# A change to a kernel

A Trainium2 kernel in Tile for eight cores. Each change is traced through the code before it is run; then its result is given, and at the end why.

## The inputs

From the reference program:

~~~python
kernel_name = 'mk_prb_d1_jaxref_r8_77c25b'
~~~

The reference program's inputs, by name, type and shape, before any split over the cores:

~~~text
L0_attn_source: bfloat16 [32, 256, 128]
L0_attn_Wq: bfloat16 [16, 128, 64]
L0_attn_bq: bfloat16 [16, 64]
L0_attn_Wk: bfloat16 [16, 128, 64]
L0_attn_bk: bfloat16 [16, 64]
L0_attn_Wv: bfloat16 [16, 128, 64]
L0_attn_bv: bfloat16 [16, 64]
L0_attn_Wc: bfloat16 [1024, 128]
L0_attn_bc: bfloat16 [128]
L0_ffn_gate_w: bfloat16 [8, 128]
L0_ffn_gate_b: bfloat16 [8]
L0_ffn_w1: bfloat16 [8, 256, 128]
L0_ffn_b1: bfloat16 [8, 256]
L0_ffn_w3: bfloat16 [8, 256, 128]
L0_ffn_b3: bfloat16 [8, 256]
L0_ffn_w2: bfloat16 [8, 128, 128]
L0_ffn_b2: bfloat16 [8, 128]
L0_ffn_sw1: bfloat16 [256, 128]
L0_ffn_sb1: bfloat16 [256]
L0_ffn_sw3: bfloat16 [256, 128]
L0_ffn_sb3: bfloat16 [256]
L0_ffn_sw2: bfloat16 [128, 128]
L0_ffn_sb2: bfloat16 [128]
~~~

## The kernel

This version passes the check below. Lines that stand in the diff are not repeated here, as marked.

~~~python
from concourse import bass, mybir
# ... lines 2 to 7 stand in the diff
A = mybir.ActivationFunctionType
Op = mybir.AluOpType
AX = mybir.AxisListType
ET = mybir.EngineType
# ... lines 12 to 17 stand in the diff
    phys_of = {}
    for phys in range(NODE):
        phys_of[PhysicalAddress.from_phys(phys).to_logical()] = phys
    return phys_of
def kernel(tc, ins, outs):
    nc = tc.nc
    PE, DVE, ACT, POOL, SP = nc.tensor, nc.vector, nc.scalar, nc.gpsimd, nc.sync
    g = {k.replace("L0_attn_", "").replace("L0_ffn_", "f_"): v for k, v in ins.items()}
    out = outs[0]
    with (
        tc.sbuf_pool(name="const", bufs=1) as cp,
        tc.sbuf_pool(name="work", bufs=3) as wp,
        tc.psum_pool(name="accp", bufs=1) as ap_,
        tc.psum_pool(name="ps", bufs=6) as pp,
        tc.tile_pool(name="dram", bufs=1, space=bass.MemoryType.DRAM) as dp,
# ... lines 33 to 67 stand in the diff
        for nm in ("w1", "w3"):
            W = cp.tile([128, 9, 2, 128], BF, name=nm + "n")
            SP.dma_start(out=W[:, 0:8], in_=g["f_" + nm][:, :, :].rearrange("e (f two) d -> f e two d", two=2))
            SP.dma_start(out=W[:, 8], in_=g["f_s" + nm][:, :].rearrange("(f two) d -> f two d", two=2))
            b = cp.tile([128, 9, 2], BF, name=nm + "b")
            bn = nm.replace("w", "b")
            with nc.allow_non_contiguous_dma(reason="small"):
                SP.dma_start(out=b[:, 0:8], in_=g["f_" + bn][:, :].rearrange("e (f two) -> f e two", two=2))
                SP.dma_start(out=b[:, 8], in_=g["f_s" + bn][:].rearrange("(f two) -> f two", two=2))
            wn[nm] = (W, b)
        w2n = cp.tile([128, 9, 128], BF, name="w2n")
        SP.dma_start(out=w2n[:, 0:8], in_=g["f_w2"][:, :, :].rearrange("e d f -> d e f"))
        SP.dma_start(out=w2n[:, 8], in_=g["f_sw2"][:, :])
        brow = cp.tile([10, 128], BF, name="brow")
        SP.dma_start(out=brow[0:8], in_=g["f_b2"][:, :])
        SP.dma_start(out=brow[8:9], in_=g["bc"][:].unsqueeze(0))
        SP.dma_start(out=brow[9:10], in_=g["f_sb2"][:].unsqueeze(0))
        I128 = cp.tile([128, 128], BF, name="I128")
# ... lines 86 to 91 stand in the diff
        L2 = cp.tile([128, 2, 64], BF, name="L2")
        POOL.memset(M2[:], 0.0)
        POOL.memset(L1[:], 0.0)
        POOL.memset(L2[:], 0.0)
        for hh in (0, 64):
            h = slice(hh, hh + 64)
            POOL.affine_select(out=M2[h], in_=M2[h], pattern=[[1, 2], [2, 32]], base=0, channel_multiplier=-1,
                               compare_op=Op.is_ge, fill=-1e30)
            POOL.affine_select(out=L1[h], in_=L1[h], pattern=[[1, 2], [2, 64]], base=0, channel_multiplier=-1,
                               compare_op=Op.not_equal, fill=1.0)
            POOL.affine_select(out=L2[h], in_=L2[h], pattern=[[1, 2], [2, 64]], base=-64, channel_multiplier=-1,
                               compare_op=Op.not_equal, fill=1.0)
        POOL.tensor_copy(M1[:], M2[:])
        for hh in (0, 64):
            POOL.memset(M1[hh:hh + 1], -1e30)
            POOL.memset(L1[hh:hh + 1, :, 0:32], 0.0)
            POOL.memset(L1[hh:hh + 1, :, 32:64], 1.0)
        for _ in range(12):
            PE.matmul(ps()[:], lhsT=warm[:, 0:128], rhs=warm[:], start=True, stop=True)
        ioi = cp.tile([128, NH], I32, name="ioi")
        ioh = cp.tile([128, 128], BF, name="ioh")
        io = cp.tile([128, 24], F32, name="io")
        U = cp.tile([128, 128], BF, name="U")
        tri = cp.tile([128, 8, 8], F32, name="tri")
        H8 = cp.tile([128, 8], F32, name="H8")
        Self = cp.tile([128, 128], F32, name="Self")
        pcol = cp.tile([128, 1], I32, name="pcol")
        pf = cp.tile([128, 1], F32, name="pf")
        def dispatch_consts():
            POOL.iota(ioi[:], pattern=[[1, NH]], base=0, channel_multiplier=0)
            POOL.tensor_copy(io[:], ioi[:, 0:24])
            POOL.tensor_copy(ioh[:], ioi[:, 0:128])
            POOL.memset(U[:], 1.0)
            POOL.affine_select(out=U[:], in_=U[:], pattern=[[1, 128]], base=0, channel_multiplier=-1, compare_op=Op.is_gt, fill=0.0)
            POOL.memset(tri[:], 1.0)
            POOL.affine_select(out=tri[:], in_=tri[:], pattern=[[1, 8], [-1, 8]], base=0, channel_multiplier=0, compare_op=Op.is_gt, fill=0.0)
            POOL.memset(H8[:], 1.0)
            POOL.affine_select(out=H8[:], in_=H8[:], pattern=[[-16, 8]], base=0, channel_multiplier=1, compare_op=Op.is_ge, fill=0.0)
# ... lines 130 to 135 stand in the diff
            pmf = cp.tile([128, 1], F32, name="pmf")
            DVE.tensor_copy(pmf[:], pm[:])
            DVE.tensor_scalar(Self[:].rearrange("p (r l) -> p r l", l=16), io[:, 0:16].unsqueeze(1).to_broadcast([128, 8, 16]),
                              pmf[:], None, Op.is_equal)
        acc = ap_.tile([128, 8, 128], F32, name="acc")
        st = cp.tile([128, 8, 6], F32, name="st")
        mv = cp.tile([128, 8, 2], F32, name="mv")
        rstd = cp.tile([128, 8], F32, name="rstd")
        Xt = X[:].rearrange("p b i d -> p (b i) d")
        xnA = cp.tile([128, 8, 128], BF, name="xnA")
        cw = cp.tile([128, 8, 10], BF, name="cw")
        cwT = cp.tile([10, 8, 128], BF, name="cwT")
# ... lines 148 to 153 stand in the diff
            return ap.to_broadcast([128, 8, 8])
        def gate():
            gT = cp.tile([128, 9], BF, name="gT")
            xT = cp.tile([128, 8, 128], BF, name="xT")
            pt = ps(BF)
            for t in range(8):
                PE.transpose(pt[:, t * 128:(t + 1) * 128], Xt[:, t], I128[:])
            ACT.copy(xT[:].rearrange("d t p -> d (t p)"), pt[:])
            pt = ps(BF)
            PE.transpose(pt[:, 0:8], gwn[:], I128[0:8, 0:8])
            DVE.memset(gT[:, 8:9], 1.0)
            DVE.tensor_copy(gT[:, 0:8], pt[:, 0:8])
            pg = acc[:, 0:2].rearrange("p t d -> p (t d)")
            for t in range(8):
                PE.matmul(pg[:, t * 9:(t + 1) * 9], lhsT=xT[:, t], rhs=gT[:], start=True, stop=True)
            PE.matmul(pg[:, 128:136], lhsT=warm[:, 0:128], rhs=gT[:, 0:8], start=True, stop=True)
            yield
            lg = cp.tile([128, 8, 8], F32, name="lg")
            csum = cp.tile([128, 8], F32, name="csum")
            DVE.tensor_copy(csum[:], pg[:, 128:136])
            mc = cp.tile([128, 8, 8], F32, name="mc")
            DVE.tensor_tensor(mc[:], bc8(mv[:, :, 0:1]), bc8(csum[:].unsqueeze(1)), Op.mult)
            DVE.tensor_tensor(lg[:], pg[:, 0:72].rearrange("p (t e) -> p t e", e=9)[:, :, 0:8], mc[:], Op.subtract)
            DVE.tensor_tensor(lg[:], lg[:], bc8(rstd[:].unsqueeze(2)), Op.mult)
            m8 = cp.tile([128, 8], F32, name="m8")
            DVE.reduce_max(m8[:], lg[:], axis=AX.X)
            DVE.tensor_tensor(lg[:], lg[:], bc8(m8[:].unsqueeze(2)), Op.subtract)
            ex = cp.tile([128, 8, 8], F32, name="ex")
            ACT.activation(ex[:], lg[:], A.Exp)
            yield
            s8 = cp.tile([128, 8], F32, name="s8")
            DVE.reduce_sum(s8[:], ex[:], axis=AX.X)
            DVE.reciprocal(s8[:], s8[:])
            DVE.tensor_tensor(ex[:], ex[:], bc8(s8[:].unsqueeze(2)), Op.mult)
            bia = cp.tile([128, 8, 8], F32, name="bia")
            DVE.tensor_tensor(bia[:], ex[:], bc8(gbB[:].unsqueeze(1)), Op.add)
            top = cp.tile([128, 8, 8], F32, name="top")
            ti = cp.tile([128, 8, 8], U32, name="ti")
            for t in range(8):
                DVE.max(top[:, t], bia[:, t])
            for t in range(8):
                DVE.max_index(ti[:, t], top[:, t], bia[:, t])
            tf = cp.tile([128, 8, 2], F32, name="tf")
            DVE.tensor_copy(tf[:], ti[:, :, 0:2])
            oh = cp.tile([128, 2, 8, 8], F32, name="oh")
            for c in range(2):
                DVE.tensor_tensor(oh[:, c], bc8(tf[:, :, c:c + 1]), bc8(io[:, 0:8].unsqueeze(1)), Op.is_equal)
            mkb = cp.tile([128, 9, 8], BF, name="mkb")
            DVE.memset(mkb[:, 8], 0.0)
            DVE.tensor_tensor(mkb[:, 0:8], oh[:, 0], oh[:, 1], Op.add)
            yield
            pk = ps()
            PE.matmul(pk[:, 0:72], lhsT=U[:], rhs=mkb[:].rearrange("p t e -> p (t e)"), start=True, stop=False)
            for d in range(1, 9):
                PE.matmul(pk[:, 8 * d:72], lhsT=warm[:, 0:128], rhs=mkb[:, 0:9 - d].rearrange("p t e -> p (t e)"), start=False, stop=(d == 8))
            tmp = cp.tile([128, 2, 8, 8], F32, name="tmp")
            cwc = cp.tile([128, 2, 8], F32, name="cwc")
            exB = ex[:].unsqueeze(1).to_broadcast([128, 2, 8, 8])
            DVE.tensor_tensor(tmp[:], oh[:], exB, Op.mult)
            DVE.reduce_sum(cwc[:], tmp[:], axis=AX.X)
            DVE.memset(cw[:], 1.0)
            DVE.tensor_tensor(cw[:, :, 0:8], ex[:], mkb[:, 0:8], Op.mult)
            pkS = cp.tile([128, 72], F32, name="pkS")
            DVE.tensor_copy(pkS[:], pk[:, 0:72])
            nbi = cp.tile([128, 8], I32, name="nbi")
            DVE.tensor_scalar(nbi[:], pkS[:, 64:72], 127.0, None, Op.add)
            DVE.tensor_scalar(nbi[:], nbi[:], 7, None, Op.logical_shift_right)
            nbf = cp.tile([128, 8], F32, name="nbf")
            DVE.tensor_copy(nbf[:], nbi[:])
            t88 = cp.tile([128, 8, 8], F32, name="t88")
            base = cp.tile([128, 8], F32, name="base")
            DVE.tensor_tensor(t88[:], tri[:], bc8(nbf[:].unsqueeze(1)), Op.mult)
            DVE.reduce_sum(base[:], t88[:], axis=AX.X)
            incl = cp.tile([128, 8], F32, name="incl")
            DVE.tensor_tensor(incl[:], base[:], nbf[:], Op.add)
            bcmp = cp.tile([1, 24, 8], F32, name="bcmp")
            DVE.tensor_tensor(bcmp[:], incl[0:1].unsqueeze(1).to_broadcast([1, 24, 8]), io[0:1].unsqueeze(2).to_broadcast([1, 24, 8]), Op.is_le)
            bef = cp.tile([1, 24], F32, name="bef")
            DVE.reduce_sum(bef[:], bcmp[:], axis=AX.X)
            DVE.tensor_scalar(blk[:], bef[:], 7.0, None, Op.min)
            base128 = cp.tile([128, 8], F32, name="base128")
            DVE.tensor_scalar(base128[:], base[:], 128.0, None, Op.mult)
            pos = cp.tile([128, 8, 8], F32, name="pos")
            DVE.tensor_tensor(pos[:], pkS[:, 0:64].rearrange("p (t e) -> p t e", e=8), bc8(base128[:].unsqueeze(1)), Op.add)
            DVE.tensor_tensor(tmp[:], oh[:], pos[:].unsqueeze(1).to_broadcast([128, 2, 8, 8]), Op.mult)
            slot = cp.tile([128, 2, 8], F32, name="slot")
            DVE.reduce_sum(slot[:], tmp[:], axis=AX.X)
            si = cp.tile([128, 2, 16], I32, name="si")
            sif = si[:].rearrange("p a x -> p (a x)")
            DVE.tensor_copy(sif[:, 0:16], slot[:].rearrange("p c t -> p (c t)"))
            DVE.tensor_scalar(sif[:, 16:32], sif[:, 0:16], 7, None, Op.logical_shift_right)
            DVE.tensor_scalar(sif[:, 0:16], sif[:, 0:16], 127, None, Op.bitwise_and)
            lohi = cp.tile([128, 2, 16], BF, name="lohi")
            DVE.tensor_copy(lohi[:], si[:])
            LO = cp.tile([128, 16, 128], BF, name="LO")
            VAL = cp.tile([128, 16, 4, 24], BF, name="VAL")
            for q in range(2):
                DVE.tensor_tensor(LO[:, 8 * q:8 * q + 8], lohi[:, 0, 8 * q:8 * q + 8].unsqueeze(2).to_broadcast([128, 8, 128]),
                                  ioh[:].unsqueeze(1).to_broadcast([128, 8, 128]), Op.is_equal)
            one = VAL[:, :, 2]
            DVE.tensor_tensor(one, lohi[:, 1].unsqueeze(2).to_broadcast([128, 16, 24]), io[:].unsqueeze(1).to_broadcast([128, 16, 24]), Op.is_equal)
            DVE.tensor_scalar(VAL[:, :, 0], one, pf[:], None, Op.mult)
            DVE.tensor_tensor(VAL[:, :, 1], one, io[:, 0:16].unsqueeze(2).to_broadcast([128, 16, 24]), Op.mult)
            DVE.tensor_tensor(VAL[:, :, 3], one, cwc[:].rearrange("p c t -> p (c t)").unsqueeze(2).to_broadcast([128, 16, 24]), Op.mult)
            yield
            pi = ps()
            for q in range(16):
                PE.matmul(pi[:, 0:96], lhsT=LO[:, q], rhs=VAL[:, q].rearrange("p v b -> p (v b)"), start=(q == 0), stop=(q == 15))
            DVE.tensor_copy(tab[:].rearrange("p v b -> p (v b)"), pi[:, 0:96])
            sel_const()
            v1i = cp.tile([128, 24], I32, name="v1i")
            DVE.tensor_copy(v1i[:], tab[:, 1])
# ... lines 266 to 272 stand in the diff
            yield
            pj = ps()
            PE.matmul(pj[:, 0:NH], lhsT=Self[:], rhs=R8[:].rearrange("p x h -> p (x h)"), start=True, stop=True)
            DVE.tensor_copy(tokidx[:], pj[:, 0:NH])
            rowf = cp.tile([128, 24], F32, name="rowf")
            DVE.scalar_tensor_tensor(rowf[:], tab[:, 0], 16.0, tab[:, 1], Op.mult, Op.add)
            inv = cp.tile([128, 24], F32, name="inv")
            DVE.tensor_scalar(inv[:], tab[:, 2], -4096.0, 4096.0, Op.mult, Op.add)
            DVE.tensor_tensor(rowu[:], rowf[:], inv[:], Op.add)
            for q in range(3):
                POOL.indirect_copy(xs[:, 1008 * q:1008 * q + 1020], xnA[:].rearrange("d t p -> d (t p)"), tokidx[:, 63 * q:63 * q + 64],
                                   i_know_this_is_slow=True)
            yield
            pt = ps(BF)
            for t in range(8):
                PE.transpose(pt[0:10, t * 128:(t + 1) * 128], cw[:, t], I128[:])
            DVE.tensor_copy(cwT[:].rearrange("e t p -> e (t p)"), pt[0:10])
            yield
# ... lines 291 to 351 stand in the diff
                w //= 2
                t = wp.tile([128, n, w], F32, name="tr%d" % w)
                POOL.tensor_tensor(t[:], cur[:, :, 0:w], cur[:, :, w:2 * w], Op.add)
                cur = t[:]
            pend.append((dst, cur))
        pend = []
        def scores_0(p):
            E0 = wp.tile([128, 2, 4, 256], BF, name="E0", bufs=2)
# ... lines 360 to 367 stand in the diff
                                       accum_out=sums[:, p, 2 * hb + k, 0, h:h + 1])
        def scores_1(p):
# ... lines 370 to 377 stand in the diff
        def recips(p):
            while pend:
                dst, cur = pend.pop(0)
                DVE.reduce_sum(dst, cur, axis=AX.X)
            DVE.reciprocal(rec[:, p], sums[:, p])
        Vs = {}
        def values(p):
            V = wp.tile([128, 4, 2, 2, 64], BF, name="V")
            Vs[p] = V
            for hb in range(2):
                t = ps()
                for b in range(2):
                    for kt in range(2):
                        o = (2 * b + kt) * 128
                        PE.matmul(t[:, o:o + 128], lhsT=xnJ[:, 2 * hb + b, kt].rearrange("d i q -> d (i q)"),
                                  rhs=Wt["Wv"][:, 2 * p:2 * p + 2], start=True, stop=True)
                DVE.tensor_tensor(V[:, 2 * hb:2 * hb + 2].rearrange("k b t h d -> k (b t h) d"), t[:].rearrange("k (x d) -> k x d", d=64),
                                  rec[:, p, 2 * hb:2 * hb + 2].rearrange("k b t h -> k (b t h)").unsqueeze(2).to_broadcast([128, 8, 64]), Op.mult)
        def av(p):
            E0, E1 = Es[p]
            HT = wp.tile([128, 4, 2, 128], BF, name="HT", bufs=2)
            HTs[p] = HT
            for hb in range(2):
# ... lines 401 to 418 stand in the diff
                    PE.matmul(acc[:, 2 * b + i], lhsT=HTs[p][:, b, i], rhs=Wc[:, p], start=False, stop=False, skip_group_check=True)
        wT = cp.tile([128, 9, 5, 128], BF, name="wT")
        def prep_sub(k, e0, e1):
            W, b = wn[("w1", "w3")[k]]
            Wv_ = W[:, e0:e1].rearrange("f e two d -> f (e two) d")
            n = 2 * (e1 - e0)
            POOL.tensor_tensor(Wv_[:, :, 0:127], Wv_[:, :, 0:127], Wv_[:, :, 127:128].to_broadcast([128, n, 127]), Op.subtract)
            POOL.tensor_copy(Wv_[:, :, 127], b[:, e0:e1].rearrange("f e two -> f (e two)"))
        def prep_tr(e):
            pt = ps(BF)
            for k in range(2):
                PE.transpose(pt[:, k * 128:(k + 1) * 128], wn["w1"][0][:, e, k], I128[:])
                PE.transpose(pt[:, (2 + k) * 128:(3 + k) * 128], wn["w3"][0][:, e, k], I128[:])
            PE.transpose(pt[:, 512:640], w2n[:, e], I128[:])
            ACT.copy(wT[:, e].rearrange("d k f -> d (k f)"), pt[:, 0:640])
        Wb = cp.tile([128, NB, 5, 128], BF, name="Wb")
        def wload_blocks():
            for b in range(NB):
                e = nc.values_load(blk[0:1, b:b + 1], engines=[ET.SP], min_val=0, max_val=7)
                SP.dma_start(out=Wb[:, b].unsqueeze(1), in_=wT[:, bass.ds(e, 1)])
        xnPf = xnA[:].rearrange("d t p -> d (t p)")
# ... lines 440 to 497 stand in the diff
                                            in_offset=None, bounds_check=2047, oob_is_err=False)
# ... lines 499 to 534 stand in the diff
                scores_0(p + 1)
            if p == 0:
                next(gt)
# ... lines 538 to 588 stand in the diff
                for arm in tc.SwitchCoreId(ENG, n=128):
                    rank = arm.logical % 8
                    to = PhysicalAddress.from_phys(phys_of[arm.logical - rank], node_id=arm.node_id_4)
                    m = fab.reachable_engines(arm.pa.rid, int(arm.pa.se_id), to.rid, int(to.se_id))
                    n_eng = bin(m).count("1")
                    if rank == 0:
                        if c == 1:
                            cc.wait_entry_barrier(synchronizes=[R[:]])
                            for k in range(2):
                                cc.wait_inc(cc.sems[k], 3 * 16 + 4 * 8, acquire=[R[:]])
                            for r in range(1, 8):
                                SP.dma_start(out=out[4 * r:4 * r + 4].rearrange("b (p i) d -> p b i d", i=2),
                                             in_=R[:, r].rearrange("p (b i d) -> p b i d", b=4, i=2))
                            SP.dma_start(out=out[0:4].rearrange("b (p i) d -> p b i d", i=2),
                                         in_=Y[:].rearrange("p (b i d) -> p b i d", b=4, i=2))
                    else:
                        assert n_eng == (16 if rank < 4 else 8)
# ... lines 606 to 611 stand in the diff
~~~

## The check

Each version is built for the chip and then run in the instruction-level simulator with its race detector on. The run must end, and the outputs must be finite and agree with the reference within bounds. A version can fail by a data race, a semaphore race, a deadlock, NaN or inf, wrong values, a read of memory that it has not written, or a refusal by the build. The simulator fills memory that was never written with NaN and refuses most reads of bytes that still belong to an earlier tile. Tile gives a tile its slot at its first write; tiles of one tag take their slots in the order in which the code first writes them, while other ready work may be reordered; a deadlock over slots is found when the kernel is built.

## Change 1, to the kernel above

~~~diff
--- before.py
+++ after.py
@@ -2,6 +2,7 @@
 from concourse.libnrt import PhysicalAddress, fabric_of
 F32 = mybir.dt.float32
 BF = mybir.dt.bfloat16
+I16 = mybir.dt.int16
 I32 = mybir.dt.int32
 U32 = mybir.dt.uint32
 U16 = mybir.dt.uint16
@@ -12,6 +13,7 @@
 NODE = 128
 NB = 23
 NH = 192
+NS = 4
 def input_shard_spec():
     return {"L0_attn_source": (("core_a", "core_b", "hbm"), None, None)}
 def _targets():
@@ -33,35 +35,39 @@
     ):
         def ps(dt=F32):
             return pp.tile([128, 512 if dt == F32 else 1024], dt, name="ps", tag="ps")
-        region = tc.manual_schedule(engines={ET.Pool})
+        region = tc.manual_schedule(engines={ET.PE, ET.Activation, ET.Pool})
         region.__enter__()
         epst = cp.tile([128, 1], F32, name="epst")
         DVE.memset(epst[:], 1e-5)
         scr = cp.tile([128, 1], F32, name="scr")
+        sd = cp.tile([128, 8], F32, name="sd")
+        ACT.activation(scr[:], epst[:], A.Sqrt)
         warm = cp.tile([128, 512], BF, name="warm")
         DVE.memset(warm[:], 1.0)
         X = cp.tile([128, 4, 2, 128], BF, name="X")
         Xsrc = g["source"][:, :, :].rearrange("b (p i) d -> p b i d", i=2)
-        Wt = {w: cp.tile([128, 16, 64], BF, name=w + "s") for w in ("Wq", "Wk", "Wv")}
-        bkn = cp.tile([8, 128], BF, name="bkn")
+        Wr = {w: cp.tile([128, 16, 64], BF, name=w + "r") for w in ("Wk", "Wq", "Wv")}
+        Wt = {w: cp.tile([128, 16, 64], BF, name=w + "t") for w in ("Wk", "Wq", "Wv")}
+        br = {}
+        def wload(w, hh):
+            SP.dma_start(out=Wr[w][:, 8 * hh:8 * hh + 8], in_=g[w][8 * hh:8 * hh + 8].rearrange("h d k -> d h k"))
+        def bload(w):
+            br[w] = cp.tile([1, 16, 64], BF, name="b" + w)
+            ACT.dma_start(out=br[w][:], in_=g["b" + w[1]][:, :].unsqueeze(0))
         SP.dma_start(out=X[:, 0:2], in_=Xsrc[:, 0:2])
         ACT.dma_start(out=X[:, 2:4], in_=Xsrc[:, 2:4])
+        wload("Wk", 0)
+        bload("Wk")
+        wload("Wq", 0)
         gwn = cp.tile([8, 128], BF, name="gwn")
         ACT.dma_start(out=gwn[:], in_=g["f_gate_w"][:, :])
         gbB = cp.tile([128, 8], BF, name="gbB")
         ACT.dma_start(out=gbB[:], in_=g["f_gate_b"][:].partition_broadcast(128))
-        ACT.activation(scr[:], epst[:], A.Sqrt)
-        def wload(w, hh):
-            SP.dma_start(out=Wt[w][:, 8 * hh:8 * hh + 8], in_=g[w][8 * hh:8 * hh + 8].rearrange("h d k -> d h k"))
-        wload("Wk", 0)
-        wload("Wq", 0)
-        SP.dma_start(out=bkn[:], in_=g["bk"][:, :].rearrange("(p a) k -> p (a k)", a=2))
-        SP.dma_start(out=Wt["Wv"][0:127], in_=g["Wv"][:, 0:127, :].rearrange("h d k -> d h k"))
-        SP.dma_start(out=Wt["Wv"][127:128], in_=g["bv"][:, :].unsqueeze(0))
-        WvB = cp.tile([128, 16, 64], BF, name="WvB")
-        SP.dma_start(out=WvB[:], in_=g["Wv"][:, 127, :].partition_broadcast(128))
+        bload("Wv")
+        wload("Wv", 0)
         wload("Wk", 1)
         wload("Wq", 1)
+        wload("Wv", 1)
         Wc = cp.tile([128, 8, 128], BF, name="Wcs")
         SP.dma_start(out=Wc[:], in_=g["Wc"][:, :].rearrange("(p q) d -> q p d", q=128))
         wn = {}
@@ -86,6 +92,12 @@
         POOL.memset(I128[:], 1.0)
         POOL.affine_select(out=I128[:], in_=I128[:], pattern=[[1, 128]], base=0, channel_multiplier=-1,
                            compare_op=Op.is_equal, fill=0.0)
+        Wd = cp.tile([128, 128], BF, name="Wd")
+        POOL.affine_select(out=Wd[:], in_=I128[:], pattern=[[0, 128]], base=127, channel_multiplier=-1, compare_op=Op.is_gt, fill=-1.0)
+        POOL.memset(Wd[:, 127:128], 0.0)
+        e127 = cp.tile([1, 128], BF, name="e127")
+        POOL.memset(e127[:], 0.0)
+        POOL.memset(e127[:, 127:128], 1.0)
         M1 = cp.tile([128, 2, 32], BF, name="M1")
         M2 = cp.tile([128, 2, 32], BF, name="M2")
         L1 = cp.tile([128, 2, 64], BF, name="L1")
@@ -130,6 +142,10 @@
             POOL.affine_select(out=H8[:], in_=H8[:], pattern=[[16, 8]], base=15, channel_multiplier=-1, compare_op=Op.is_ge, fill=0.0)
             POOL.iota(pcol[:], pattern=[[0, 1]], base=0, channel_multiplier=1)
             POOL.tensor_copy(pf[:], pcol[:])
+        iot = cp.tile([128, 1024], I16, name="iot")
+        zero = cp.tile([128, 256], BF, name="zero")
+        def late_consts():
+            POOL.iota(iot[:], pattern=[[1, 1024]], base=0, channel_multiplier=0)
         def sel_const():
             pm = cp.tile([128, 1], I32, name="pm")
             DVE.tensor_scalar(pm[:], pcol[:], 15, None, Op.bitwise_and)
@@ -148,6 +164,7 @@
         blk = cp.tile([1, 24], I32, name="blk")
         tokidx = cp.tile([128, NH], U16, name="tokidx")
         xs = cp.tile([128, 16 * NH], BF, name="xs")
+        tok = cp.tile([128, 24], F32, name="tok")
         tab = cp.tile([128, 4, 24], F32, name="tab")
         rowu = cp.tile([128, 24], U32, name="rowu")
         def bc8(ap):
@@ -266,7 +283,6 @@
             DVE.tensor_scalar(v1i[:], v1i[:], 7, None, Op.bitwise_and)
             v1f = cp.tile([128, 24], F32, name="v1f")
             DVE.tensor_copy(v1f[:], v1i[:])
-            tok = cp.tile([128, 24], F32, name="tok")
             DVE.scalar_tensor_tensor(tok[:], v1f[:], 128.0, tab[:, 0], Op.mult, Op.add)
             R8 = cp.tile([128, 24, 8], F32, name="R8")
             DVE.tensor_tensor(R8[:], tok[:].unsqueeze(2).to_broadcast([128, 24, 8]), H8[:].unsqueeze(1).to_broadcast([128, 24, 8]), Op.mult)
@@ -291,61 +307,71 @@
             for t in range(8):
                 PE.matmul(acc[:, t], lhsT=cwT[:, t], rhs=brow[:], start=False, stop=False, skip_group_check=True)
         xn = cp.tile([128, 8, 128], BF, name="xn")
-        xnT = cp.tile([128, 8, 128], BF, name="xnT")
         xnJ = cp.tile([128, 4, 2, 2, 64], BF, name="xnJ")
-        for t in range(8):
-            DVE.bn_stats(st[:, t], Xt[:, t])
-        gt = gate()
-        next(gt)
-        for t in range(8):
-            DVE.bn_aggr(mv[:, t], st[:, t])
-        ACT.activation(rstd[:], mv[:, :, 1], A.Sqrt, bias=epst[:])
-        DVE.reciprocal(rstd[:], rstd[:])
-        ACT.activation(scr[:], epst[:], A.Exp)
-        for hb in range(2):
-            for t in range(4 * hb, 4 * hb + 4):
+        def norm(hb):
+            T = range(4 * hb, 4 * hb + 4)
+            for t in T:
+                DVE.bn_stats(st[:, t], Xt[:, t])
+            for t in T:
+                DVE.bn_aggr(mv[:, t], st[:, t])
+            r = rstd[:, 4 * hb:4 * hb + 4]
+            ACT.activation(sd[:, 4 * hb:4 * hb + 4], mv[:, 4 * hb:4 * hb + 4, 1], A.Sqrt, bias=epst[:])
+            DVE.reciprocal(r, sd[:, 4 * hb:4 * hb + 4])
+            for t in T:
                 DVE.tensor_scalar(xn[:, t], Xt[:, t], mv[:, t, 0:1], rstd[:, t:t + 1], Op.subtract, Op.mult)
+            DVE.memset(xn[:, 4 * hb:4 * hb + 4, 127:128], 1.0)
+        def xtrans(hb):
             pt = ps(BF)
             for t in range(4):
                 PE.transpose(pt[:, t * 128:(t + 1) * 128], xn[:, 4 * hb + t], I128[:])
-            d = xnT[:, 4 * hb:4 * hb + 4].rearrange("d t p -> d (t p)")
-            if hb:
-                DVE.tensor_copy(d, pt[:, 0:512])
-            else:
-                ACT.copy(d, pt[:, 0:512])
-        bkT = cp.tile([128, 8], F32, name="bkT")
-        pt = ps(BF)
-        PE.transpose(pt[:, 0:8], bkn[:], I128[0:8, 0:8])
-        DVE.tensor_copy(bkT[:], pt[:, 0:8])
+            DVE.tensor_copy(xnJ[:, 2 * hb:2 * hb + 2].rearrange("d b j i q -> d b i j q"),
+                            pt[:, 0:512].rearrange("d (b i j q) -> d b i j q", b=2, i=2, j=2))
+        def wprep(w, hh):
+            t = ps()
+            PE.matmul(t[:], lhsT=Wd[:], rhs=Wr[w][:, 8 * hh:8 * hh + 8], start=True, stop=(w == "Wq"))
+            if w != "Wq":
+                PE.matmul(t[:], lhsT=e127[:], rhs=br[w][:, 8 * hh:8 * hh + 8], start=False, stop=True)
+            ACT.copy(Wt[w][:, 8 * hh:8 * hh + 8].rearrange("d h k -> d (h k)"), t[:])
+        norm(0)
+        wprep("Wk", 0)
+        wprep("Wq", 0)
+        xtrans(0)
+        norm(1)
+        ACT.activation(scr[:], sd[:, 7:8], A.Exp)
+        xtrans(1)
+        gt = gate()
         def seed():
             for hb in range(2):
                 PE.matmul(acc[:, 4 * hb:4 * hb + 4], lhsT=I128[:], rhs=X[:, 2 * hb:2 * hb + 2], start=True, stop=False,
                           skip_group_check=True)
         QTs, KTs, Es, HTs = {}, {}, {}, {}
+        xnJf = xnJ[:].rearrange("d b j i q -> d (b j i q)")
         def kproj(p):
             KTs[p] = wp.tile([128, 4, 2, 2, 64], BF, name="KT", bufs=2)
             for hb in range(2):
                 t = ps()
-                PE.matmul(t[:], lhsT=Wt["Wk"][:, 2 * p:2 * p + 2], rhs=xnT[:, 4 * hb:4 * hb + 4], start=True, stop=True)
-                DVE.tensor_scalar(KTs[p][:, 2 * hb:2 * hb + 2].rearrange("d b j i q -> d b i j q"),
-                                  t[:].rearrange("d (b i j q) -> d b i j q", b=2, i=2, j=2), bkT[:, p:p + 1], None, Op.add)
+                PE.matmul(t[:], lhsT=Wt["Wk"][:, 2 * p:2 * p + 2], rhs=xnJf[:, 512 * hb:512 * hb + 512], start=True, stop=True)
+                DVE.tensor_copy(KTs[p][:, 2 * hb:2 * hb + 2].rearrange("d b j i q -> d (b j i q)"), t[:])
         def qproj(p):
-            QTs[p] = wp.tile([128, 4, 2, 128], BF, name="QT", bufs=2)
+            QTs[p] = wp.tile([128, 4, 2, 2, 64], BF, name="QT", bufs=2)
             for hb in range(2):
                 t = ps()
-                PE.matmul(t[:], lhsT=Wt["Wq"][:, 2 * p:2 * p + 2], rhs=xnT[:, 4 * hb:4 * hb + 4], start=True, stop=True)
-                ACT.copy(QTs[p][:, 2 * hb:2 * hb + 2].rearrange("d b i q -> d (b i q)"), t[:])
+                PE.matmul(t[:], lhsT=Wt["Wq"][:, 2 * p:2 * p + 2], rhs=xnJf[:, 512 * hb:512 * hb + 512], start=True, stop=True)
+                ACT.copy(QTs[p][:, 2 * hb:2 * hb + 2].rearrange("d b j i q -> d (b j i q)"), t[:])
         sums = cp.tile([128, 8, 4, 2, 2], F32, name="sums")
         rec = cp.tile([128, 8, 4, 2, 2], F32, name="rec")
-        def scores_j(p, kt, b, ds_):
-            ds_ = [d.rearrange("k (i w) -> k i w", i=2) for d in ds_]
+        def scores(p, kt, bs, banks):
+            nb, w = len(bs), 256 - 128 * kt
+            ds_ = [u[:, 0:nb * w].rearrange("k (b w) -> k b w", b=nb) for u in banks]
             lh = [slice(0, 64), slice(64, 128)]
-            for d, h in zip(ds_, lh):
-                PE.matmul(d, lhsT=KTs[p][h, b, kt].rearrange("d i q -> d (i q)"), rhs=QTs[p][h, b, :, 64 * kt:128], start=True, stop=False)
-            for d, h in zip(ds_, lh):
-                PE.matmul(d[:, :, 0:32], lhsT=L1[h].rearrange("d i q -> d (i q)"), rhs=M1[h], start=False, stop=False)
-            for d, h in zip(ds_, lh):
-                PE.matmul(d[:, :, 32:64], lhsT=L2[h].rearrange("d i q -> d (i q)"), rhs=M2[h], start=False, stop=True)
+            for k, b in enumerate(bs):
+                for d, h in zip(ds_, lh):
+                    PE.matmul(d[:, k], lhsT=KTs[p][h, b, kt].rearrange("d i q -> d (i q)"),
+                              rhs=QTs[p][h, b, kt:2].rearrange("d j i q -> d (j i q)"), start=(k == 0), stop=False, skip_group_check=True)
+            for o, L, M in ((0, L1, M1), (32, L2, M2)):
+                for d, h in zip(ds_, lh):
+                    PE.matmul(d[:, :, 0:128].rearrange("k b (i q) -> k b i q", i=2)[:, :, :, o:o + 32], lhsT=L[h].rearrange("d i q -> d (i q)"),
+                              rhs=M[h].unsqueeze(1).to_broadcast([64, nb, 2, 32]), start=False, stop=True, skip_group_check=True)
         def tree(src, n, w, dst):
             cur = src
             while w > 32:
@@ -360,8 +386,7 @@
             Es[p] = [E0]
             for hb in range(2):
                 t = (ps(), ps())
-                for k in range(2):
-                    scores_j(p, 0, 2 * hb + k, [u[:, 256 * k:256 * k + 256] for u in t])
+                scores(p, 0, (2 * hb, 2 * hb + 1), t)
                 for h in range(2):
                     for k in range(2):
                         ACT.activation(E0[:, h, 2 * hb + k], t[h][:, 256 * k:256 * k + 256], A.Exp, scale=0.125,
@@ -370,8 +395,7 @@
             E1 = wp.tile([128, 2, 4, 128], BF, name="E1")
             Es[p].append(E1)
             t = (ps(), ps())
-            for b in range(4):
-                scores_j(p, 1, b, [u[:, 128 * b:128 * b + 128] for u in t])
+            scores(p, 1, range(4), t)
             for h in range(2):
                 ACT.activation(E1[:, h].rearrange("k b q -> k (b q)"), t[h][:], A.Exp, scale=0.125)
                 tree(E1[:, h], 4, 128, sums[:, p, :, 1, h])
@@ -401,18 +425,13 @@
                 t = ps()
                 for k in range(2):
                     b = 2 * hb + k
-                    d = t[:, 256 * k:256 * k + 256].rearrange("k (i q) -> k i q", i=2)
+                    d = t[:, 256 * k:256 * k + 256]
                     for h in range(2):
-                        PE.matmul(d[64 * h:64 * h + 64], lhsT=Vs[p][:, b, 0, h], rhs=E0[:, h, b].rearrange("k (i q) -> k i q", i=2),
-                                  start=True, stop=False)
+                        PE.matmul(d[64 * h:64 * h + 64], lhsT=Vs[p][:, b, 0, h], rhs=E0[:, h, b], start=True, stop=False)
                     for h in range(2):
-                        PE.matmul(d[64 * h:64 * h + 64, :, 64:128], lhsT=Vs[p][:, b, 1, h],
-                                  rhs=E1[:, h, b].rearrange("k (i q) -> k i q", i=2), start=False, stop=True)
-                d = HT[:, 2 * hb:2 * hb + 2].rearrange("d b i q -> d (b i q)")
-                if hb == 0 and p % 2:
-                    ACT.copy(d, t[:])
-                else:
-                    DVE.tensor_copy(d, t[:])
+                        PE.matmul(d[64 * h:64 * h + 64, 128:256], lhsT=Vs[p][:, b, 1, h], rhs=E1[:, h, b], start=False, stop=True)
+                d = HT[:, 2 * hb:2 * hb + 2].rearrange("d b i (j q) -> d b j i q", j=2)
+                DVE.tensor_copy(d, t[:].rearrange("d (b j i q) -> d b j i q", b=2, j=2, i=2))
         def project(p):
             for b in range(4):
                 for i in range(2):
@@ -440,58 +459,66 @@
         Y = cp.tile([128, 1024], BF, name="Y")
         R = cp.tile([128, 8, 1024], BF, name="R")
         yd = dp.tile([2048, 128], BF, name="yd")
+        OH = cp.tile([128, NB - 4 * NS, 8, 128], BF, name="OH")
         scatters = []
         def blocks(u):
             return range(4 * u, min(4 * u + 4, NB)) if u < 6 else range(4)
-        H = {}
-        def up(u):
+        def unit(u):
             n = 128 * len(blocks(u))
-            hs, cps = {}, {}
-            for k in (3, 2, 0, 1):
-                hs[k] = ps()
+            def mm(k):
+                t = ps()
                 if u < 6:
                     for i, b in enumerate(blocks(u)):
-                        PE.matmul(hs[k][:, 128 * i:128 * i + 128], lhsT=Wb[:, b, k], rhs=xs[:, 128 * b:128 * b + 128], start=True, stop=True)
+                        PE.matmul(t[:, 128 * i:128 * i + 128], lhsT=Wb[:, b, k], rhs=xs[:, 128 * b:128 * b + 128], start=True, stop=True)
                 else:
-                    PE.matmul(hs[k][:], lhsT=wT[:, 8, k], rhs=xnPf[:, (u - 6) * 512:(u - 5) * 512], start=True, stop=True)
-                if k != 1:
-                    cps[k] = wp.tile([128, 512], BF, name="h%d" % k)
-                    ACT.copy(cps[k][:, 0:n], hs[k][:, 0:n])
-            l_ = wp.tile([128, 512], BF, name="l")
-            l = l_[:, 0:n]
-            u__ = wp.tile([128, 512], BF, name="u")
-            u_ = u__[:, 0:n]
-            DVE.tensor_tensor(u_, cps[0][:, 0:n], cps[2][:, 0:n], Op.mult)
+                    PE.matmul(t[:], lhsT=wT[:, 8, k], rhs=xnPf[:, (u - 6) * 512:(u - 5) * 512], start=True, stop=True)
+                return t[:, 0:n]
+            def tl(nm, **k):
+                return wp.tile([128, 512], BF, name=nm, **k)[:, 0:n]
+            h = [mm(0), mm(2)]
+            c = [tl("h0", bufs=2), tl("h2", bufs=2)]
+            for k in range(2):
+                ACT.copy(c[k], h[k])
+            u_ = tl("u")
+            DVE.tensor_tensor(u_, c[0], c[1], Op.mult)
             DVE.tensor_scalar(u_, u_, 7.0, None, Op.min)
-            DVE.tensor_tensor(l, hs[1][:, 0:n], cps[3][:, 0:n], Op.mult)
+            th = tl("th")
+            ACT.activation(th, u_, A.Tanh, scale=0.851)
+            yield
+            h1, h3 = mm(1), mm(3)
+            c3 = tl("h3", bufs=2)
+            ACT.copy(c3, h3)
+            l = tl("l")
+            DVE.tensor_tensor(l, h1, c3, Op.mult)
             DVE.tensor_scalar(l, l, -7.0, 1.0, Op.max, Op.add)
-            DVE.tensor_scalar(l, l, 8.0, None, Op.min)
-            H[u] = (u_, l, n)
-        def tanh(u):
-            u_, l, n = H[u]
-            th = wp.tile([128, 512], BF, name="th")
-            ACT.activation(th[:, 0:n], u_, A.Tanh, scale=0.851)
-            H[u] += (th,)
-        def gated(u):
-            u_, l, n, th_ = H[u]
-            th = th_[:, 0:n]
-            DVE.tensor_scalar(th, th, 0.5, 0.5, Op.mult, Op.add)
-            DVE.tensor_tensor(th, th, u_, Op.mult)
-            a = wp.tile([128, 512], BF, name="a")
-            DVE.tensor_tensor(a[:, 0:n], th, l, Op.mult)
-            H[u] = a
-        def down(u):
-            a = H[u]
+            DVE.tensor_scalar(l, l, 8.0, 0.5, Op.min, Op.mult)
+            yield
+            v = tl("v")
+            w = tl("w")
+            DVE.tensor_tensor(v, u_, l, Op.mult)
+            DVE.tensor_tensor(w, v, th, Op.mult)
+            yield
             if u >= 6:
                 for k in range(4):
-                    PE.matmul(acc[:, 4 * (u - 6) + k], lhsT=a[:, k * 128:(k + 1) * 128], rhs=wT[:, 8, 4], start=False, stop=False, skip_group_check=True)
+                    for a in (v, w):
+                        PE.matmul(acc[:, 4 * (u - 6) + k], lhsT=a[:, k * 128:(k + 1) * 128], rhs=wT[:, 8, 4], start=False, stop=False, skip_group_check=True)
                 return
             t = ps()
             yS = wp.tile([128, 4, 128], BF, name="yS")
             m = len(blocks(u))
             for i, b in enumerate(blocks(u)):
-                PE.matmul(t[:, 128 * i:128 * i + 128], lhsT=a[:, 128 * i:128 * i + 128], rhs=Wb[:, b, 4], start=True, stop=True)
-            DVE.tensor_tensor(yS[:, 0:m], t[:, 0:128 * m].rearrange("s (b d) -> s b d", d=128),
+                for a in (v, w):
+                    PE.matmul(t[:, 128 * i:128 * i + 128], lhsT=a[:, 128 * i:128 * i + 128], rhs=Wb[:, b, 4], start=(a is v), stop=(a is w))
+            if u >= NS:
+                ACT.copy(yS[:, 0:m].rearrange("s b d -> s (b d)"), t[:, 0:n])
+                for c in range(2):
+                    for i, b in enumerate(blocks(u)):
+                        for k in range(4 * c, 4 * c + 4):
+                            PE.matmul(acc[:, k], lhsT=OH[:, b - 4 * NS, k], rhs=yS[:, i], start=False, stop=(b == NB - 1), skip_group_check=True)
+                    if u == 5:
+                        yield
+                return
+            DVE.tensor_tensor(yS[:, 0:m], t[:, 0:n].rearrange("s (b d) -> s b d", d=128),
                               tab[:, 3, 4 * u:4 * u + m].unsqueeze(2).to_broadcast([128, m, 128]), Op.mult)
             for i, b in enumerate(blocks(u)):
                 x = POOL.indirect_dma_start(out=yd[:, :], out_offset=bass.IndirectOffsetOnAxis(ap=rowu[:, b:b + 1], axis=0), in_=yS[:, i],
@@ -499,36 +526,27 @@
                 for y in scatters:
                     tc.declare_no_dep(x.ins, y.ins, reason="each slot has a row of its own")
                 scatters.append(x)
-        def experts():
-            for s_ in range(9):
-                if s_ >= 1:
-                    tanh(s_ - 1)
-                    gated(s_ - 1)
-                if s_ < 8:
-                    up(s_)
-                    yield
-                if s_ >= 1:
-                    down(s_ - 1)
-                    yield
+        def onehot(b):
+            DVE.tensor_scalar(OH[:, b - 4 * NS].rearrange("s t p -> s (t p)"), iot[:], tok[:, b:b + 1], tab[:, 3, b:b + 1], Op.is_equal, Op.mult)
         kproj(0)
         qproj(0)
+        scores_0(0)
         next(gt)
-        scores_0(0)
-        DVE.memset(xn[:, :, 127:128], 1.0)
-        pt = ps(BF)
-        for t in range(8):
-            PE.transpose(pt[:, t * 128:(t + 1) * 128], xn[:, t], I128[:])
-        for hb in range(2):
-            DVE.tensor_copy(xnJ[:, 2 * hb:2 * hb + 2].rearrange("d b j i q -> d b i j q"),
-                            pt[:, 512 * hb:512 * hb + 512].rearrange("d (b i j q) -> d b i j q", b=2, i=2, j=2))
+        next(gt)
+        wprep("Wv", 0)
         dispatch_consts()
-        next(gt)
-        POOL.tensor_sub(Wt["Wv"][0:127], Wt["Wv"][0:127], WvB[0:127])
         kproj(1)
         scores_1(0)
         qproj(1)
         seed()
-        ffn = experts()
+        next(gt)
+        POOL.memset(zero[:], 0.0)
+        SP.dma_start(out=yd[:, :].rearrange("(p x c) d -> p x (c d)", x=8, c=2), in_=zero[:].unsqueeze(1).to_broadcast([128, 8, 256]))
+        pending = [unit(u) for u in (6, 7, 0, 1, 2, 3, 4, 5)]
+        def ffn(n):
+            for _ in range(n):
+                while pending and next(pending[0], "end") == "end":
+                    pending.pop(0)
         for p in range(8):
             recips(p)
             if p < 7:
@@ -538,51 +556,57 @@
             values(p)
             if p > 0:
                 project(p - 1)
+            if p == 1:
+                for w in ("Wk", "Wq", "Wv"):
+                    wprep(w, 1)
             if p == 3:
                 next(gt)
-            if p == 5:
+            if p == 4:
                 next(gt, None)
-            if p > 4:
-                next(ffn)
+            if p > 2:
+                ffn(2)
             if p < 6:
                 kproj(p + 2)
             if p < 7:
                 scores_1(p + 1)
+            if p < 3:
+                prep_sub(0, 6 - 3 * p, 9 - 3 * p)
+                prep_sub(1, 6 - 3 * p, 9 - 3 * p)
             if p == 0:
                 for i in range(2):
                     POOL.tensor_copy(xnA[:].rearrange("d (b i) (j q) -> d b i j q", i=2, j=2)[:, :, i], xnJ[:, :, :, i])
-            if p < 3:
-                prep_sub(0, 3 * p, 3 * p + 3)
-                prep_sub(1, 3 * p, 3 * p + 3)
+            if p == 3:
+                late_consts()
             av(p)
             if p < 6:
                 qproj(p + 2)
             if 1 <= p < 4:
-                for e in range(3 * p - 3, 3 * p):
+                for e in range(9 - 3 * p, 12 - 3 * p):
                     prep_tr(e)
             if p == 2:
                 next(gt)
             if p == 3:
                 wload_blocks()
-            if p == 4:
                 next(gt, None)
-            if p > 4:
-                next(ffn)
-                next(ffn)
+            if p > 2:
+                ffn(2)
+            if p > 5:
+                for b in range(4 * NS, NB)[p - 6::2]:
+                    onehot(b)
         project(7)
-        next(gt, None)
-        for _ in ffn:
-            pass
-        region.__exit__(None, None, None)
+        while len(pending) > 1:
+            ffn(1)
         Yt = cp.tile([128, 2, 8, 128], BF, name="Yt")
         SP.dma_start(out=Yt[:].rearrange("p c t d -> p (c t) d"), in_=yd[:, :].rearrange("(p x) d -> p x d", x=16))
-        def combine(c):
+        ffn(3)
+        for c in range(2):
             for k in range(2):
-                PE.matmul(acc[:, 4 * c:4 * c + 4], lhsT=I128[:], rhs=Yt[:, k, 4 * c:4 * c + 4], start=False, stop=(k == 1), skip_group_check=True)
+                PE.matmul(acc[:, 4 * c:4 * c + 4], lhsT=I128[:], rhs=Yt[:, k, 4 * c:4 * c + 4], start=False, stop=False, skip_group_check=True)
+        ffn(1)
+        region.__exit__(None, None, None)
         phys_of = _targets()
         fab = fabric_of(nc.trn_type)
         ENG = [ET.Pool, ET.SP]
-        combine(0)
         DVE.tensor_copy(Y[:, 0:512], acc[:, 0:4].rearrange("p t d -> p (t d)"))
         with tc.collective(replica_groups=[list(range(8))], shared_outs=[R[:]], sems=2) as cc:
             def send(c):
@@ -606,6 +630,6 @@
                         cc.remote_dma(R[:, rank, 512 * c:512 * c + 512], Y[:, 512 * c:512 * c + 512], remote_sem=cc.sems[c],
                                       pid=to.pnc, routing_id=to.rid, dma_engine_mask=m)
             send(0)
-            combine(1)
+            ffn(1)
             ACT.copy(Y[:, 512:1024], acc[:, 4:8].rearrange("p t d -> p (t d)"))
             send(1)
~~~

### Trace

1. Hunks in order.
 - New `I16` and `NS = 4`. The manual region now covers PE, Activation and Pool, and new tile `sd` is added.
 - Raw weights `Wr`, prepared weights `Wt` and bias rows `br` replace the direct loads, `bkn` and `WvB`.
 - New constants `Wd`, `e127`, `iot`, `zero`; `tok` moves out of `gate`.
 - `norm`, `xtrans`, `wprep` replace the flat prologue and `xnT`.
 - `QT`, scores and `av` use (j i q) order, and `scores` fills a whole bank per call.
 - `unit` replaces `up`/`tanh`/`gated`/`down`. Blocks 16 to 22 go through one-hot `OH` matmuls into `acc`, and `yd` is zero-filled.
 - The loop, the tail and the collective's middle call are rearranged.

2. Weights. `Wd` copies `I128` where 127 - p > 0, and row 127 becomes -1; `memset(Wd[:, 127:128], 0.0)` clears the last column. So out[m] = W[m] - W[127] for m < 127, and 0 at m = 127, where `e127` adds the bias for Wk and Wv. `norm` sets feature 127 to 1.0. A normalised row sums to zero, so x_127·W_127 equals minus the sum of the others times W_127, and the product is preserved. Q had no bias before and has none now. Both `br` rows are loaded by `bload`, and `Wd` and `e127` are written by Pool before `wprep`. Half 1 is prepared at p == 1, while its first reader is `kproj(4)` at p = 2. Each reader has its writer ahead of it.

3. Scores. For kt = 0, nb = 2 and w = 256; for kt = 1, nb = 4 and w = 128; both fill 512 columns. Does `start=(k == 0)` lose data? The Trainium skill's PSUM page says that the first flag clears bits for the bank on the written quadrants. Later k find clear bits and overwrite; the mask matmuls, issued afterwards, find set bits and add. The two heads occupy different row halves but write separate tiles `t[0]` and `t[1]`, so within one call of `scores` the different row tiles do not share a bank. Masks cover the first 128 columns per batch, (i q) with j = kt, which is the diagonal block. In `av`, E1 adds at 128:256, the j = 1 half; k = 0 completes before k = 1 starts. The HT copy reorders j and i back, with four free dims as the `xnJ` copy has.

4. `gate` calls. There are three before the loop, then p = 0 (VAL), p = 2 (`tab`, `tok`), p = 3 early (`tokidx`, `rowu`, `xs`), p = 3 late (`cwT`), p = 4 (`brow`). `dispatch_consts` precedes the third. `pg` sits in acc bank 0; its reads are emitted in call two, before `seed()`, so seed's overwrite has a tracked WAR to wait on.

5. Unit stepping. One step runs one segment; an end pops and runs the next unit's first segment. Step 1 is 6A, step 4 is 6D + 7A, step 7 is 7D + 0A, step 19 is 3D + 4A, step 20 is 4B. p = 3..7 give 20 steps. After the loop: 4C, then 4D + 5A leaves one pending. `ffn(3)` runs 5B, 5C and 5D for c = 0; the Yt matmuls follow; `ffn(1)` does c = 1; the last `ffn(1)`, inside the collective, only finishes the generator and issues nothing.

6. Are the sources ready? 6A at p = 3 reads `wT[:, 8]`: `prep_tr(8)` is emitted at p = 1 after `prep_sub` of 6..8 at p = 0. 0A at p = 4 reads `Wb` and `xs`, both emitted at p = 3, and `prep_tr` of 0..2 precedes `wload_blocks`. One-hots: p = 6 takes 16, 18, 20, 22 and p = 7 takes 17, 19, 21, so all seven precede 4D. `iot` is written at p = 3. All closed.

7. Values. v + w = u·l/2·(1 + tanh), the old gated value. Valid slots have tok = t·128 + p, matching `iot`; empty slots have weight 0 in `tab[:, 3]`, so their one-hot is zero. Rows of `yd` for blocks 16 to 22 are no longer scattered. Does Yt read unwritten DRAM? The zero DMA covers 128·16 = 2048 rows and is emitted before any scatter. Could a later scatter overtake it because of `declare_no_dep`? That covers scatter pairs only; the first scatter depends on the fill, and Pool issues in the region's order. Scatters 0..15 are all emitted by step 19, before the Yt load.

8. PE and ACT in fixed order: is there a slot cycle? `ps` has 6 slots, and every tile is consumed in its own segment with at most two open. KT has 2: `kproj(p+2)` reuses the slot last read by `scores_1(p)`, emitted earlier. QT is alike; E0's slot is freed by `av(p-1)`. h0, h2, h3 are consumed within their segments; u, th, l, v, w have three slots for at most two live units. tr32 pends two of three. Emission order is itself a valid schedule.

9. Space, per partition, small tiles rounded to 32 bytes. Early constants through `zero` come to 40128. Adding `pm`/`pmf` 64, `st`/`mv`/`rstd` 288, `xnA`/`cw`/`cwT` 4256 and index tiles 7200 gives 51936. Gate temporaries add 15424; `xn`, `xnJ`, `sums`, `rec` add 5120, giving 72480. Then wT 11520, Wb 29440, Y 2048, R 16384, OH 14336 and Yt 4096 give 150304. Work pool: KT, QT, HT 12288; E0 8192; E1 and V 12288; tr 4608; h tiles 6144; five unit tiles 15360; yS 3072: 61952. The total is 212256, against about 212,800 (about 208 KiB in the skill's SBUF page). It fits by about 600 bytes; the rounding rule is the uncertain part. PSUM: two banks plus six, full.

10. Last `acc` writes. Bank 0 ends with the Yt matmuls at `stop=False`. The PSUM page says the last flag has no effect and that a synchronised read mid-group is allowed; `skip_group_check` is set. DVE's bank 0 copy is ordered behind PE by Tile's dependence, and bank 1 is a separate bank. New operands: each DVE op takes at most one PSUM input, Pool touches none, and both one-hot scalars are fp32.

11. Weighing. No ordering, coverage or value fault emerged. The riskiest new access is the Yt read of rows never scattered, closed by the `zero` DMA into `yd`. The residual risk is the narrow SBUF margin, a build refusal if allocation rounds more coarsely. A pass is the forecast.

Verdict before the run: it passes the check (chance of passing: 77 in 100).

### Result

The version passed the check.

## Why change 1 passed

A near version read memory that it had not written, or went out of bounds:

~~~text
concourse.bass_interp.WorkerFailure: Worker process crashed during simulation: 1 (exit code 1), 2 (exit code 1), 3 (exit code 1), 4 (exit code 1), 5 (exit code 1), 6 (exit code 1), 7 (exit code 1), 8 (exit code 1)
Worker 1 raised RuntimeError: Attempt to read data for sbuf tensor zero_238 (id: 45) accessed memory that's uninitialized
(The other workers' errors are in this exception's `raised`, and on stderr.)
~~~

From that version to this one:

~~~diff
--- before.py
+++ after.py
@@ -36,5 +36,5 @@
         def ps(dt=F32):
             return pp.tile([128, 512 if dt == F32 else 1024], dt, name="ps", tag="ps")
-        region = tc.manual_schedule(engines={ET.Pool})
+        region = tc.manual_schedule(engines={ET.PE, ET.Activation, ET.Pool})
         region.__enter__()
         epst = cp.tile([128, 1], F32, name="epst")
@@ -368,5 +368,5 @@
                 for d, h in zip(ds_, lh):
                     PE.matmul(d[:, k], lhsT=KTs[p][h, b, kt].rearrange("d i q -> d (i q)"),
-                              rhs=QTs[p][h, b, kt:2].rearrange("d j i q -> d (j i q)"), start=True, stop=False, skip_group_check=True)
+                              rhs=QTs[p][h, b, kt:2].rearrange("d j i q -> d (j i q)"), start=(k == 0), stop=False, skip_group_check=True)
             for o, L, M in ((0, L1, M1), (32, L2, M2)):
                 for d, h in zip(ds_, lh):
@@ -460,5 +460,4 @@
         R = cp.tile([128, 8, 1024], BF, name="R")
         yd = dp.tile([2048, 128], BF, name="yd")
-        SP.dma_start(out=yd[:, :].rearrange("(p x c) d -> p x (c d)", x=8, c=2), in_=zero[:].unsqueeze(1).to_broadcast([128, 8, 256]))
         OH = cp.tile([128, NB - 4 * NS, 8, 128], BF, name="OH")
         scatters = []
@@ -543,4 +542,5 @@
         next(gt)
         POOL.memset(zero[:], 0.0)
+        SP.dma_start(out=yd[:, :].rearrange("(p x c) d -> p x (c d)", x=8, c=2), in_=zero[:].unsqueeze(1).to_broadcast([128, 8, 256]))
         pending = [unit(u) for u in (6, 7, 0, 1, 2, 3, 4, 5)]
         def ffn(n):
~~~

The place most easily broken is the new zero fill of `yd`, because it needs two writes in the right order. Blocks 16 to 22 no longer scatter: `if u >= NS:` sends them through `OH` into `acc`. Their rows of `yd` get data only from the fill, yet the `Yt` load reads all 2048 rows.

The fill itself reads `zero`, whose only writer is `POOL.memset(zero[:], 0.0)`. In this version the memset stands directly before the `SP.dma_start(out=yd...)`, so Tile sees a write followed by a read and makes SP wait for Pool.

The near version traced the same DMA beside `yd = dp.tile(...)`, well before the memset. Tile derives dependences from the order of tracing, so that read had no earlier writer to wait for. Its message names the tile: `zero_238` read while "uninitialized". Moving the DMA below the memset is the difference that bears on that message.

After the move the fill still precedes every scatter, since scatters first come from `unit(0)`. `tc.declare_no_dep` exempts only pairs of scatters, so each scatter still depends on the fill. The rule is in the message and the check's text: memory never written may not be read by a DMA such as this fill.

On a chip. No chip run of this version is shown, and a pass in the simulator leaves that open.

The trace in hindsight. One wording of step 8 is too wide: the twelve warm-up tiles of `PE.matmul(ps()[:], lhsT=warm[:, 0:128], rhs=warm[:], start=True, stop=True)` are written and never consumed, which does not change its conclusion. Step 7 decided it: `yd` is fully covered, 128·16 = 2048 rows, before any scatter. It did not ask who writes `zero` before the fill reads it, which is the very fault of the near version; the line `POOL.memset(zero[:], 0.0)` goes unmentioned. The result settles the doubt of step 9: the sum of 212256 bytes recounts correctly, against about 212,800 the margin is about 600, and the build accepted the kernel. It also shows that the fixed PE and Activation order of step 8 builds without a slot deadlock. Steps 2 to 6 rest on printed lines.

To carry over. When a change adds a DMA that clears a buffer from a constant tile, check that the constant's own memset is traced before that DMA, as well as that the DMA precedes the buffer's other writers and readers.
